# A change to a kernel

A Trainium2 kernel in raw Bass for eight cores. Each change is traced through the code before it is run; then its result is given, and at the end why.

## The inputs

From the reference program:

~~~python
kernel_name = 'mk_seq_preln_d1_jaxref_2048_bbc73f'
def setup_inputs(seed: int = 0):
    np.random.seed(seed)
    _w = jnp.asarray
    def _L0_attn_setup():
        import jax, jax.numpy as jnp
        import numpy as np
        B, T, D_IN, D_OUT = (2, 2048, 2048, 2048)
        N_HEADS, N_KV_HEADS = (32, 8)
        HEAD_DIM = D_OUT // N_HEADS
        N_REP = N_HEADS // N_KV_HEADS
        ROPE_BASE = 10000.0
        def _rope_freqs(head_dim, length, base=ROPE_BASE):
            theta = 1.0 / base ** (jnp.arange(0, head_dim, 2, dtype=jnp.float32) / head_dim)
            pos = jnp.arange(length, dtype=jnp.float32)
            freqs = jnp.outer(pos, theta)
            return (jnp.cos(freqs), jnp.sin(freqs))
        def _apply_rope(x, cos, sin):
            half = x.shape[-1] // 2
            x1, x2 = (x[..., :half], x[..., half:])
            c = cos[None, None, :, :]
            s = sin[None, None, :, :]
            return jnp.concatenate([x1 * c - x2 * s, x2 * c + x1 * s], axis=-1)
        key = jax.random.key(seed)
        ks = jax.random.split(key, 5)
        scale = 1.0 / np.sqrt(D_IN)
        return {'x': jax.random.normal(ks[0], (B, T, D_IN), dtype=jnp.float32), 'Wq': jax.random.normal(ks[1], (D_IN, D_OUT), dtype=jnp.float32) * scale, 'Wk': jax.random.normal(ks[2], (D_IN, N_KV_HEADS * HEAD_DIM), dtype=jnp.float32) * scale, 'Wv': jax.random.normal(ks[3], (D_IN, N_KV_HEADS * HEAD_DIM), dtype=jnp.float32) * scale, 'Wo': jax.random.normal(ks[4], (D_OUT, D_OUT), dtype=jnp.float32) * scale}
    _L0_attn_in = _L0_attn_setup()
    def _L0_ffn_setup():
        import jax, jax.numpy as jnp
        import numpy as np
        SEQ, BS, D, F, E = (1024, 2, 2048, 2048, 8)
        key = jax.random.key(seed)
        ks = jax.random.split(key, 8)
        s = 0.02
        return {'hidden_states': jax.random.normal(ks[0], (SEQ, BS, D), jnp.float32), 'router_w': jax.random.normal(ks[1], (D, E), jnp.float32) * s, 'gate_w': jax.random.normal(ks[2], (E, D, F), jnp.float32) * s, 'up_w': jax.random.normal(ks[3], (E, D, F), jnp.float32) * s, 'down_w': jax.random.normal(ks[4], (E, F, D), jnp.float32) * s, 'shared_gate_w': jax.random.normal(ks[5], (D, F), jnp.float32) * s, 'shared_up_w': jax.random.normal(ks[6], (D, F), jnp.float32) * s, 'shared_down_w': jax.random.normal(ks[7], (F, D), jnp.float32) * s}
    _L0_ffn_in = _L0_ffn_setup()
    _d = {
        "L0_attn_x": _L0_attn_in["x"],
        "L0_attn_Wq": _L0_attn_in["Wq"],
        "L0_attn_Wk": _L0_attn_in["Wk"],
        "L0_attn_Wv": _L0_attn_in["Wv"],
        "L0_attn_Wo": _L0_attn_in["Wo"],
        "L0_ffn_router_w": _L0_ffn_in["router_w"],
        "L0_ffn_gate_w": _L0_ffn_in["gate_w"],
        "L0_ffn_up_w": _L0_ffn_in["up_w"],
        "L0_ffn_down_w": _L0_ffn_in["down_w"],
        "L0_ffn_shared_gate_w": _L0_ffn_in["shared_gate_w"],
        "L0_ffn_shared_up_w": _L0_ffn_in["shared_up_w"],
        "L0_ffn_shared_down_w": _L0_ffn_in["shared_down_w"],
    }
    _x0 = _d["L0_attn_x"]
    _d["L0_attn_x"] = jax.random.normal(jax.random.fold_in(jax.random.key(seed), 1), (2, 4096, 2048), dtype=_x0.dtype)
    del _x0
    return _d
~~~

## The kernel

This version passes the check below. Parts that the changes do not touch are left out, as marked.

~~~python
import contextlib
import numpy as np
import ml_dtypes
import concourse.bass as bass
import concourse.mybir as mybir
from concourse.bass_utils import run_bass_kernel_spmd
F32 = mybir.dt.float32
BF16 = mybir.dt.bfloat16
AF = mybir.ActivationFunctionType
ALU = mybir.AluOpType
AX = mybir.AxisListType
BFNP = ml_dtypes.bfloat16
I32 = mybir.dt.int32
U8 = mybir.dt.uint8
D = 2048
T = 4096
NT = 1024
NDC = 16
NBLK = 8
BT = 512
NPAIR = 16
LAG = 3
NP = 6
KB = 1024
NE = 8
NSB = 15
NSL = NSB * 128
NC1 = 16
NC2 = 8
XLATE = 3
NU = 4
class Mem:
    def __init__(self, nc):
        def din(name, shape, dtype):
            return nc.dram_tensor(name, shape, dtype, kind="ExternalInput").ap()
        self.d_xbt = din("xbt", [D, T], F32)
        self.d_xot = din("xot", [D, NT], F32)
        self.d_wq = din("wq_l", [16, 128, 16, 128], F32)
        self.d_wk = din("wk_l", [128, 16, 512], F32)
        self.d_wv = din("wv_l", [128, 16, 512], F32)
        self.d_wo = din("wo_l", [4, 128, 16, 512], F32)
        self.d_rw = din("rw_l", [128, 128], F32)
        self.d_xtok = din("xtok", [NT, D], F32)
        self.d_wgu = din("wgu_l", [NE, NC1, 128, 4096], F32)
        self.d_wdn = din("wdn_l", [NE, NC2, 128, 4096], F32)
        self.d_sgu = din("sgu_l", [NC1, 128, 4096], F32)
        self.d_sdn = din("sdn_l", [NC2, 128, 4096], F32)
        self.d_id = din("identf", [128, 128], F32)
        self.d_idb = din("identb", [128, 128], BF16)
        self.d_ltri = din("ltri", [128, 128], BF16)
        self.d_tok = din("tokid", [128, 16], I32)
        self.d_rt = din("rotT", [128, 128], BF16)
        self.d_ck = din("crepk", [128, T], BF16)
        self.d_sk = din("srepk", [128, T], BF16)
        self.d_cq = din("crepq", [128, NT], BF16)
        self.d_sq = din("srepq", [128, NT], BF16)
        self.d_msk = din("cmask", [128, 64], BF16)
        self.d_cn = din("consts", [128, 40], F32)
        self.d_y = nc.dram_tensor("y", [NT, D], F32, kind="ExternalOutput").ap()
        def dram(name, shape, dtype):
            return nc.dram_tensor(name, shape, dtype, kind="Internal").ap()
        self.d_xln = dram("xln_dram", [NT, D], BF16)
        self.d_x1 = dram("x1_dram", [128, NC2 * 8 * 256], F32)
        self.d_res = dram("res_dram", [128, NC2 * 8 * 256], F32)
        self.d_slot = dram("slot_dram", [NSL, 2], I32)
        self.d_yc = [dram(f"yc_dram{c}", [NSL, 256], F32) for c in range(NC2)]
        base = (nc.sbuf_base + 31) // 32 * 32
        R0 = base
        R2 = R0 + 32 * KB
        R1 = R2 + 32 * KB
        R3 = R1 + 33 * KB
        R5 = R3 + 32 * KB
        RES = R5 + 13 * KB
        assert RES + 64 * KB <= nc.sbuf_base + nc.sbuf_bytes_remaining
        def at(name, shape, dtype, off):
            return nc.alloc_sbuf_tensor_at(name, shape, dtype, offset=off).ap()
        self.k_sb = at("k_sb", [128, 4 * T], BF16, R0)
        self.v_sb = at("v_sb", [128, 32 * 768], BF16, RES)
        self.xown = [at(f"xown{i}", [128, NDC * 512], BF16, R2 + 16 * KB * i) for i in range(2)]
        self.ctx_sb = at("ctx_sb", [128, NDC * NT], BF16, R3)
        cur = [R5]
        def r5(name, shape, dtype):
            off = (cur[0] + 31) // 32 * 32
            cur[0] = off + shape[1] * (2 if dtype == BF16 else 4)
            assert cur[0] <= R5 + 13 * KB
            return at(name, shape, dtype, off)
        self.consts = r5("consts_sb", [128, 40], F32)
        self.ident = r5("ident_sb", [128, 128], F32)
# ... lines 89 to 128 left out
        self.wo_sb = [at("wo_sb0", [128, NDC * 512], BF16, R2),
                      at("wo_sb1", [128, NDC * 512], BF16, R2 + 16 * KB),
                      at("wo_sb2", [128, NDC * 512], BF16, R0 + 16 * KB),
                      at("wo_sb3", [128, NDC * 512], BF16, RES + 48 * KB)]
        self.xt = [at(f"xt{i}", [128, D], F32, RES + 8 * KB * i) for i in range(3)]
        self.xln = [at(f"xln{i}", [128, D], BF16, W8 + 4 * KB * i) for i in range(2)]
        self.xlnT = at("xlnT", [128, NDC * NT], BF16, R1)
        SM = RES + 24 * KB
        self.bst = at("bst", [128, 24], F32, SM)
        self.mv = at("mv", [128, 2], F32, SM + 128)
        self.sd2 = at("sd2", [128, 1], F32, SM + 160)
        self.nmr = at("nmr", [128, 1], F32, SM + 192)
        self.w8 = at("w8", [128, 8], F32, SM + 224)
        self.mx8 = at("mx8", [128, 1], F32, SM + 256)
        self.cnt = at("cnt", [128, 64], F32, SM + 320)
        self.off = at("off", [128, 72], F32, SM + 640)
        self.nb = at("nb", [128, 8], F32, SM + 960)
        self.bs = at("bs", [128, 8], F32, SM + 1024)
        self.rk = at("rk", [128, 64], F32, SM + 1088)
        self.sl8 = at("sl8", [128, 8], F32, SM + 1408)
        self.ebf = at("ebf", [128, 16], F32, SM + 1472)
        self.places = at("places", [128, 64 * KB], U8, R0)
        self.ring = [self.places[:, 8 * KB * p:8 * KB * (p + 1)].bitcast(BF16) for p in range(8)]
        self.hsT = at("hsT", [128, NC1 * NT], BF16, R3)
        self.s1 = [at("s1_0", [128, 512], BF16, R1 + 32 * KB), r5("s1_1", [128, 512], BF16)]
        self.stg = [at(f"stg{i}", [128, 1024], F32, R1 + 4 * KB * i) for i in range(NU)]
        self.xsT = at("xsT", [128, NDC * NSL], BF16, RES)
        self.xrow = at("xrow", [128, D], BF16, RES + 60 * KB)
        self.hT = at("hT", [128, NC1 * NSL], BF16, R1)
        self.sl = [at(f"sl{i}", [128, 128], F32, W8 + 512 * i) for i in range(4)]
        self.h = [at(f"h{i}", [128, 128], BF16, W8 + 2 * KB + 256 * i) for i in range(4)]
        self.yst = [at(f"yst{i}", [128, 5 * 256], F32, RES + 5 * KB * i) for i in range(3)]
        self.yg = [at(f"yg{i}", [128, 8 * 256], F32, RES + 16 * KB + 8 * KB * i) for i in range(2)]
        self.rs = [at(f"rs{i}", [128, 8 * 256], F32, RES + 32 * KB + 8 * KB * i) for i in range(2)]
        with contextlib.ExitStack() as st:
            def ps(name, shape):
                return st.enter_context(nc.psum_tensor(name, shape, F32)).ap()
            self.ps_k = [ps(f"ps_k{i}", [128, 512]) for i in range(2)]
# ... lines 167 to 170 left out
        with contextlib.ExitStack() as st:
            def ps(name, shape):
                return st.enter_context(nc.psum_tensor(name, shape, F32)).ap()
# ... lines 174 to 176 left out
            self.ps_q = [ps(f"ps_q{i}", [128, 512]) for i in range(2)]
        with contextlib.ExitStack() as st:
            def ps(name, shape, dtype=F32):
                return st.enter_context(nc.psum_tensor(name, shape, dtype)).ap()
            self.ps_w = [ps(f"ps_w{i}", [128, 512]) for i in range(4)]
            self.ps_t = [ps(f"ps_t{i}", [128, 1024], BF16) for i in range(2)]
            self.ps_l = [ps(f"ps_l{i}", [128, 512]) for i in range(2)]
class Sems:
    NAMES = (
        "cn id rt msk ck wk wv x0 x1 x2 init dch "
        "sm sq ssq xc var sd rc kp ka kr kt kd vp ve "
        "wq0 wq1 qp qa qr q34 sc ex mk av cev cs "
        "k2 zero zs wo0 wo1 wo2 wo3 xi0 xi1 xi2 wm xa st rt2 rs2 xl tt xt0 xt1 "
        "x1s0 x1s1 x1s2 xls0 xls1 lg lgr oh rkp scr slt slf eb rwl rwc sca slr xr "
        "si hh da ul0 ul1 ul2 ul3 us0 us1 us2 us3 "
        "rg0 rg1 rg2 rg3 rg4 rg5 rg6 rg7 bk es ev tt2 dmm hv ye ys0 ys1 ys2 "
        "ga0 ga1 rl0 rl1 fa yo0 yo1"
    ).split()
    def __init__(self, nc):
        self.at = {n: nc.alloc_semaphore("s_" + n) for n in self.NAMES}
    def __getitem__(self, name):
        return self.at[name]
def gp_program(e, m, S):
    for n in range(NBLK + 2):
        if n == 1:
            e.dma_start(out=m.wk_sb.rearrange("p (c m) -> p c m", c=NDC), in_=m.d_wk).then_inc(S["wk"], 16)
            e.dma_start(out=m.wv_sb.rearrange("p (c m) -> p c m", c=NDC), in_=m.d_wv).then_inc(S["wv"], 16)
        if n >= 3:
            e.wait_ge(S["vp"], 4 * (n - 2))
        src = m.d_xbt[:, n * BT:(n + 1) * BT] if n < NBLK else m.d_xot[:, (n - NBLK) * BT:(n - NBLK + 1) * BT]
        e.dma_start(out=m.xring[(n + 1) % 3].rearrange("p (c t) -> p c t", c=NDC),
                    in_=src.rearrange("(c p) t -> p c t", p=128)).then_inc(S[f"x{(n + 1) % 3}"], 16)
    e.dma_start(out=m.rw_sb, in_=m.d_rw).then_inc(S["rwl"], 16)
    e.wait_ge(S["vp"], 4 * NBLK)
    for pair in range(NPAIR):
        if pair >= 2:
            e.wait_ge(S["qp"], 2 * (pair - 1))
        e.dma_start(out=m.wqslab[pair % 2].rearrange("p (c m) -> p c m", c=NDC),
                    in_=m.d_wq[pair]).then_inc(S[f"wq{pair % 2}"], 16)
        if pair == 11:
            e.wait_ge(S["sc"], 48 * 8)
            load_wo(e, m, S, 2)
    e.wait_ge(S["qp"], 2 * NPAIR - 1)
    load_wo(e, m, S, 0)
    e.wait_ge(S["qp"], 2 * NPAIR)
    load_wo(e, m, S, 1)
    e.wait_ge(S["cs"], 2 * NPAIR)
    load_wo(e, m, S, 3)
    def shared(k):
        src = m.d_sgu[k] if k < NC1 else m.d_sdn[k - NC1]
        e.dma_start(out=m.ring[k % 8], in_=src).then_inc(S[f"rg{k % 8}"], 16)
    e.wait_ge(S["sc"], 48 * NPAIR)
    shared(0)
    shared(1)
    e.wait_ge(S["wm"], 32)
    for k in range(2, 8):
        shared(k)
    e.wait_ge(S["slt"], 1)
    e.wait_ge(S["scr"], 1)
    e.wait_ge(S["zs"], 16)
    for i in range(8):
        e.indirect_dma_start(m.d_slot, bass.IndirectOffsetOnAxis(ap=m.idx[:, i:i + 1], axis=0),
                             m.pair_sb[:, 2 * i:2 * i + 2], None).then_inc(S["sca"], 16)
    e.wait_ge(S["slr"], 16)
    e.wait_ge(S["xls0"], 64)
    e.wait_ge(S["xls1"], 64)
    for j in range(3):
        e.wait_ge(S[f"x1s{j}"], (48, 48, 32)[j])
    def rows(b):
        if b >= 1:
            e.wait_ge(S["tt"], 16 + 2 * b)
        e.indirect_dma_start(m.xrow, None, m.d_xln,
                             bass.IndirectOffsetOnAxis(ap=m.slot_sb[:, 2 * b:2 * b + 1], axis=0)
                             ).then_inc(S["xr"], 16)
    rows(0)
    for k in range(NC1):
        e.wait_ge(S["rwc"], 2 * (k + 1))
        shared(8 + k)
        if 1 <= k - XLATE + 1 < NSB:
            rows(k - XLATE + 1)
    for b in range(NC1 - XLATE + 1, NSB):
        rows(b)
    for cc in range(NC1 + NC2):
        for ex in range(NE):
            if cc == 0:
                e.wait_ge(S["dmm"], 8 * (ex + 1))
            else:
                e.wait_ge(S["bk"], NSB * (cc - 1) + ex + 8)
            src = m.d_wgu[ex, cc] if cc < NC1 else m.d_wdn[ex, cc - NC1]
            e.dma_start(out=m.ring[ex], in_=src).then_inc(S[f"rg{ex}"], 16)
        if cc > NC1:
            gather_rows(e, m, S, cc - NC1 - 1)
    gather_rows(e, m, S, NC2 - 1)
def load_wo(e, m, S, dc):
    e.dma_start(out=m.wo_sb[dc].rearrange("p (c n) -> p c n", c=NDC), in_=m.d_wo[dc]).then_inc(S[f"wo{dc}"], 16)
def gather_rows(e, m, S, c):
    for j in range(3):
        e.wait_ge(S[f"ys{j}"], 16 * (c + 1))
    if c >= 2:
        e.wait_ge(S[f"yo{c % 2}"], 16 * (c // 2))
    else:
        e.wait_ge(S["bk"], NSB * NC1)
    for i in range(8):
        e.indirect_dma_start(m.yg[c % 2][:, i * 256:(i + 1) * 256], None, m.d_yc[c],
                             bass.IndirectOffsetOnAxis(ap=m.idx[:, i:i + 1], axis=0)
                             ).then_inc(S[f"ga{c % 2}"], 16)
def sp_program(e, m, S):
# ... lines 284 to 290 left out
    for n in range(NBLK + 2):
        if n >= 1:
            e.wait_ge(S["rc"], n)
        if n < NBLK:
            cs, sn = m.d_ck[:, n * BT:(n + 1) * BT], m.d_sk[:, n * BT:(n + 1) * BT]
        else:
            cs, sn = m.d_cq[:, (n - NBLK) * BT:(n - NBLK + 1) * BT], m.d_sq[:, (n - NBLK) * BT:(n - NBLK + 1) * BT]
        e.dma_start(out=m.ck_sb, in_=cs).then_inc(S["ck"], 16)
        e.dma_start(out=m.sk_sb, in_=sn).then_inc(S["ck"], 16)
    e.wait_ge(S["zero"], 1)
    e.dma_start(out=m.d_slot.rearrange("(b p) k -> p b k", p=128),
                in_=m.slot_sb.rearrange("p (b k) -> p b k", k=2)).then_inc(S["zs"], 16)
    e.wait_ge(S["av"], 48 * NPAIR)
    x1v = m.d_x1.rearrange("p (q i f) -> p q i f", q=NC2, i=8)
    def tile_in(i):
        e.dma_start(out=m.xt[i % 3], in_=m.d_xtok[i * 128:(i + 1) * 128, :]).then_inc(S[f"xi{i % 3}"], 16)
    for i in range(3):
        tile_in(i)
    for i in range(8):
        e.wait_ge(S["xa"], 4 * (i + 1))
        e.dma_start(out=x1v[:, :, i, :], in_=m.xt[i % 3].rearrange("p (q f) -> p q f", q=NC2)
                    ).then_inc(S[f"x1s{i % 3}"], 16)
        e.wait_ge(S["xl"], i + 1)
# ... lines 314 to 323 left out
    def half_in(u):
        e.dma_start(out=m.stg[u % NU], in_=m.d_x1[:, u * 1024:(u + 1) * 1024]).then_inc(S[f"ul{u % NU}"], 16)
# ... lines 326 to 333 left out
    for j in range(NU):
        e.wait_ge(S[f"us{j}"], 64)
    e.wait_ge(S["bk"], NSB * NC1)
    yv = m.d_y.rearrange("(i p) d -> p i d", p=128)
    def result(c):
        e.wait_ge(S["fa"], c + 1)
        e.dma_start(out=yv[:, :, c * 256:(c + 1) * 256], in_=m.yg[c % 2].rearrange("p (i f) -> p i f", i=8)
                    ).then_inc(S[f"yo{c % 2}"], 16)
    for c in range(NC2):
# ... lines 343 to 345 left out
        for j in range(3):
            e.wait_ge(S["ye"], NSB * c + 5 * (j + 1))
            e.dma_start(out=m.d_yc[c].rearrange("(b p) f -> p b f", p=128)[:, 5 * j:5 * j + 5, :],
                        in_=m.yst[j].rearrange("p (b f) -> p b f", b=5)).then_inc(S[f"ys{j}"], 16)
# ... lines 350 to 354 left out
def pe_program(e, m, S):
    def mm(out, lhsT, rhs, start, stop):
        return e.matmul(out, lhsT, rhs, start=start, stop=stop, skip_group_check=True)
    def sums(n):
        xb = m.xring[(n + 1) % 3]
        e.wait_ge(S[f"x{(n + 1) % 3}"], 16 * (n // 3 + 1))
        if n >= 1:
            e.wait_ge(S["xc"], n)
        for c in range(NDC):
            i = mm(m.ps_sum, m.ones_w, xb[:, c * BT:(c + 1) * BT], c == 0, c == NDC - 1)
        i.then_inc(S["sm"], 1)
    def squares(n):
        e.wait_ge(S["sq"], n + 1)
        if n >= 1:
            e.wait_ge(S["var"], n)
        for c in range(NDC):
            i = mm(m.ps_ssq, m.ones_w, m.xsq[:, c * BT:(c + 1) * BT], c == 0, c == NDC - 1)
        i.then_inc(S["ssq"], 1)
    def rotate(k):
        e.wait_ge(S["ka"], k + 1)
        if k >= 2:
            e.wait_ge(S["kt"], k - 1)
        mm(m.ps_r[k % 2], m.rt_sb, m.ka_t[k % 2], True, True).then_inc(S["kr"], 1)
    e.wait_ge(S["init"], 1)
    e.wait_ge(S["rt"], 16)
# ... lines 380 to 411 left out
    def q_part(pair, th, c):
        if c == 0:
            if th == 0:
                e.wait_ge(S[f"wq{pair % 2}"], 16 * (pair // 2 + 1))
            if pair >= 1:
                e.wait_ge(S["q34"], 2 * (pair - 1) + th + 1)
        i = mm(m.ps_q[th], m.wqslab[pair % 2][:, c * 128:(c + 1) * 128],
               m.xown[th][:, c * 512:(c + 1) * 512], c == 0, c == NDC - 1)
        if c == NDC - 1:
            i.then_inc(S["qp"], 1)
    def q_rotate(pair, th):
        e.wait_ge(S["qa"], 2 * pair + th + 1)
        mm(m.ps_q[th], m.rt_sb, m.qa, True, True).then_inc(S["qr"], 1)
    e.wait_ge(S["kd"], 4 * NBLK)
    e.wait_ge(S["ve"], 4 * NBLK)
# ... lines 427 to 432 left out
    for pair in range(NPAIR):
        kch = (3 - pair // 4) * T
        qs = m.qslot[pair % 2]
        for qb in range(2):
# ... lines 437 to 440 left out
            for g in range(nk + LAG):
                if g < nk:
                    lo = max(0, 32 * g - 512 * qb)
                    sc = m.ps_sc[n_sc % 2]
                    if n_sc >= 2:
                        e.wait_ge(S["ex"], n_sc - 1)
                    mm(sc[:, lo:512], m.k_sb[0:64, kch + g * 128: kch + (g + 1) * 128],
                       qs[0:64, qb * 512 + lo:(qb + 1) * 512], True, True)
                    mm(sc[:, 512 + lo:1024], m.k_sb[64:128, kch + g * 128: kch + (g + 1) * 128],
                       qs[64:128, qb * 512 + lo:(qb + 1) * 512], True, True).then_inc(S["sc"], 1)
                    n_sc += 1
                a = g - LAG
                if a >= 0:
                    lo = max(0, 32 * a - 512 * qb)
                    P = m.pslot[(first + a) % NP]
# ... lines 456 to 458 left out
                    else:
                        e.wait_ge(S["ex"], first + a + 1)
                    if a == 0 and blk >= 1:
                        e.wait_ge(S["cev"], blk)
# ... lines 463 to 466 left out
                if pair + 1 < NPAIR:
# ... lines 468 to 471 left out
                    if qb == 1 and g == 20:
                        q_rotate(pair + 1, 1)
    def turn(k, src, group):
        if k >= 2:
            e.wait_ge(S[f"xt{k % 2}"], k // 2)
        for j in range(8):
            c = 8 * group + j
            t = e.transpose(m.ps_t[k % 2][:, j * 128:(j + 1) * 128], src[:, c * 128:(c + 1) * 128], m.identb)
        t.then_inc(S["tt"], 1)
    def turn_tile(i):
        e.wait_ge(S["xl"], i + 1)
        turn(2 * i, m.xln[i % 2], 0)
        turn(2 * i + 1, m.xln[i % 2], 1)
    def route_tile(i):
        for j in range(2):
            e.wait_ge(S[f"xt{j}"], i + 1)
        if i >= 2:
            e.wait_ge(S["lgr"], i - 1)
        for c in range(NDC):
            t = mm(m.ps_l[i % 2][:, 0:8], m.xlnT[:, c * NT + i * 128: c * NT + (i + 1) * 128],
                   m.rw_sb[:, c * 8:(c + 1) * 8], c == 0, c == NDC - 1)
        t.then_inc(S["lg"], 1)
    e.wait_ge(S["cs"], 2 * NPAIR)
    e.wait_ge(S["k2"], 48)
    for i in range(8):
        for dc in range(4):
# ... lines 498 to 501 left out
            for c in range(NPAIR):
                t = mm(m.ps_w[dc], m.ctx_sb[:, c * NT + i * 128: c * NT + (i + 1) * 128],
                       m.wo_sb[dc][:, c * 512:(c + 1) * 512], c == 0, c == NPAIR - 1)
            t.then_inc(S["wm"], 1)
        if i >= 1:
            turn_tile(i - 1)
# ... lines 508 to 514 left out
    e.wait_ge(S["oh"], 8)
    mm(m.ps_l[0][:, 0:64], m.ltri, m.ohot, True, True)
    mm(m.ps_l[1][:, 0:64], m.ones_w, m.ohot, True, True).then_inc(S["rkp"], 1)
    def turn_rows(b):
        e.wait_ge(S["xr"], 16 * (b + 1))
        turn(16 + 2 * b, m.xrow, 0)
        turn(17 + 2 * b, m.xrow, 1)
    for k in range(NC1):
        e.wait_ge(S[f"rg{k % 8}"], 16 * (k // 8 + 1))
        w = m.ring[k % 8]
        for th in range(2):
            n = 2 * k + th
            if n >= 2:
                e.wait_ge(S["si"], n - 1)
            else:
                e.wait_ge(S["xa"], 32)
            for c in range(NDC):
                t = mm(m.ps_w[th], w[:, c * 256:c * 256 + 128],
                       m.xlnT[:, c * NT + th * 512: c * NT + (th + 1) * 512], c == 0, c == NDC - 1)
            if n >= 2:
                e.wait_ge(S["hh"], n - 1)
            for c in range(NDC):
                t = mm(m.ps_w[2 + th], w[:, c * 256 + 128:c * 256 + 256],
                       m.xlnT[:, c * NT + th * 512: c * NT + (th + 1) * 512], c == 0, c == NDC - 1)
            t.then_inc(S["rwc"], 1)
        if k >= XLATE:
            turn_rows(k - XLATE)
    e.wait_ge(S["hh"], 2 * NC1)
    for q in range(NC2):
        k = NC1 + q
        e.wait_ge(S[f"rg{k % 8}"], 16 * (k // 8 + 1))
        w = m.ring[k % 8]
        for i in range(8):
            n = 8 * q + i
            if n >= 4:
                e.wait_ge(S["da"], n - 3)
            for f in range(NC1):
                t = mm(m.ps_w[n % 4][:, 0:256], m.hsT[:, f * NT + i * 128: f * NT + (i + 1) * 128],
                       w[:, f * 256:(f + 1) * 256], f == 0, f == NC1 - 1)
            t.then_inc(S["dmm"], 1)
        if NC1 + q - XLATE < NSB:
            turn_rows(NC1 + q - XLATE)
    e.wait_ge(S["eb"], 1)
    place = []
    for b in range(NSB):
        r = e.alloc_register(f"place{b}")
        e.reg_load(r, m.eblk[0:1, b:b + 1])
        place.append(r)
    def block(n, b, rows):
        with e.register(f"at{n}") as r:
            e.reg_mov(r, place[b])
            v = e.snap(r, donate=True, min_val=0, max_val=7 * 16)
            start = e.lower_val(v * 512)
            for c in range(16):
                step = v * 512 + c * 512
                w = m.places[:, bass.ds(step, 512)].bitcast(BF16)
                t = mm(m.ps_w[n % 4][:, 0:256], rows[:, c * NSL + b * 128: c * NSL + (b + 1) * 128], w,
                       c == 0, c == 15)
                e.free_register(bass.RegisterHandle(name=t.ins.ins[0].regref, engine=mybir.EngineType.PE))
                if c > 0:
                    e.free_register(e.lower_val(step))
            e.free_register(start)
        t.then_inc(S["bk"], 1)
    def turn_h(n):
        c, b = n // NSB, n % NSB
        g = 4 * c + b // 4
        if b % 4 == 0:
            if g >= 2:
                e.wait_ge(S["hv"], g - 1)
        e.wait_ge(S["ev"], n + 1)
        t = e.transpose(m.ps_t[g % 2][:, (b % 4) * 128:(b % 4 + 1) * 128], m.h[n % 4], m.identb)
        t.then_inc(S["tt2"], 1)
    e.wait_ge(S["xt0"], 8 + NSB)
    e.wait_ge(S["xt1"], 8 + NSB)
    e.wait_ge(S["da"], 64)
    for cc in range(NC1 + NC2):
        if cc == NC1:
            turn_h(NSB * NC1 - 2)
            turn_h(NSB * NC1 - 1)
            e.wait_ge(S["hv"], 4 * NC1)
        for b in range(NSB):
            n = NSB * cc + b
            if b < NE:
                e.wait_ge(S[f"rg{b}"], 16 * (4 + cc))
            if cc < NC1:
                if n >= 4:
                    e.wait_ge(S["ev"], n - 3)
                block(n, b, m.xsT)
                if n >= 2:
                    turn_h(n - 2)
            else:
                k = n - NSB * NC1
                if k >= 4:
                    e.wait_ge(S["ye"], k - 3)
                block(n, b, m.hT)
def act_program(e, m, S):
    eps = m.consts[0:1, 2:3]
    def squares(n):
        e.wait_ge(S[f"x{(n + 1) % 3}"], 16 * (n // 3 + 1))
        if n >= 1:
            e.wait_ge(S["ssq"], n)
        e.activation(m.xsq, m.xring[(n + 1) % 3], AF.Square).then_inc(S["sq"], 1)
    def root(n):
        e.wait_ge(S["var"], n + 1)
        e.activation(m.rstd, m.rstd, AF.Sqrt, bias=m.consts[:, 2:3]).then_inc(S["sd"], 1)
# ... lines 620 to 639 left out
    def q_copy(pair, th):
        e.wait_ge(S["qp"], 2 * pair + th + 1)
        if 2 * pair + th >= 1:
            e.wait_ge(S["q34"], 2 * pair + th)
        e.copy(m.qa, m.ps_q[th]).then_inc(S["qa"], 1)
    for th in range(2):
        q_copy(0, th)
    n_ex = 0
    for pair in range(NPAIR):
        for qb in range(2):
            for g in range(16 * (qb + 1)):
                lo = max(0, 32 * g - 512 * qb)
                e.wait_ge(S["sc"], n_ex + 1)
                if n_ex >= NP:
                    e.wait_ge(S["av"], n_ex - NP + 1)
                e.activation(m.pslot[n_ex % NP].rearrange("p (h q) -> p h q", h=2)[:, :, lo:512],
                             m.ps_sc[n_ex % 2].rearrange("p (h q) -> p h q", h=2)[:, :, lo:512], AF.Exp,
                             bias=m.consts[:, 0:1]).then_inc(S["ex"], 1)
                n_ex += 1
                if qb == 1 and pair + 1 < NPAIR:
                    if g == 2:
                        q_copy(pair + 1, 0)
# ... lines 662 to 664 left out
    def norm_tile(i):
        e.wait_ge(S["st"], i + 1)
        e.activation(m.sd2, m.mv[:, 1:2], AF.Sqrt, bias=m.consts[:, 2:3]).then_inc(S["rt2"], 1)
        e.wait_ge(S["rs2"], i + 1)
        if i >= 2:
            e.wait_ge(S["tt"], 2 * (i - 1))
            e.wait_ge(S[f"xls{i % 2}"], 16 * (i // 2))
        e.activation(m.xln[i % 2], m.xt[i % 3], AF.Identity, bias=m.nmr, scale=m.sd2).then_inc(S["xl"], 1)
    def copy_tile(i):
        e.wait_ge(S["tt"], 2 * i + 2)
        e.copy(xT3[:, 8:16, i * 128:(i + 1) * 128], m.ps_t[1].rearrange("p (c t) -> p c t", c=8)).then_inc(S["xt1"], 1)
# ... lines 676 to 685 left out
    def copy_rows(b):
        e.wait_ge(S["tt"], 16 + 2 * b + 2)
        e.copy(xs3[:, 8:16, b * 128:(b + 1) * 128], m.ps_t[1].rearrange("p (c t) -> p c t", c=8)
               ).then_inc(S["xt1"], 1)
    for k in range(NC1):
        for th in range(2):
            n = 2 * k + th
            e.wait_ge(S["rwc"], n + 1)
            if n >= 2:
                e.wait_ge(S["hh"], n - 1)
            e.activation(m.s1[th], m.ps_w[th], AF.Silu).then_inc(S["si"], 1)
        if k >= XLATE:
            copy_rows(k - XLATE)
    for b in range(NC1 - XLATE, NSB):
        copy_rows(b)
    score = m.slot_sb.bitcast(F32)
    def copy_h(g):
        c, b0 = g // 4, 4 * (g % 4)
        w = 128 * min(4, NSB - b0)
        e.wait_ge(S["tt2"], NSB * c + b0 + w // 128)
        if g == 0:
            for j in range(NU):
                e.wait_ge(S[f"us{j}"], 64)
        e.copy(m.hT[:, c * NSL + b0 * 128: c * NSL + b0 * 128 + w], m.ps_t[g % 2][:, 0:w]).then_inc(S["hv"], 1)
    def copy_h_after(n):
        b = n % NSB
        if b % 4 == 3 or b == NSB - 1:
            copy_h(4 * (n // NSB) + b // 4)
    e.wait_ge(S["xls0"], 64)
    e.wait_ge(S["xls1"], 64)
    for n in range(NSB * NC1):
        b = n % NSB
        e.wait_ge(S["bk"], n + 1)
        if n >= 4:
            e.wait_ge(S["ev"], n - 3)
        e.activation(m.sl[n % 4], m.ps_w[n % 4][:, 0:128], AF.Silu,
                     scale=score[:, 2 * b + 1:2 * b + 2]).then_inc(S["es"], 1)
        if n >= 2:
            copy_h_after(n - 2)
    copy_h_after(NSB * NC1 - 2)
    copy_h_after(NSB * NC1 - 1)
    for n in range(NSB * NC2):
        c, b = n // NSB, n % NSB
        e.wait_ge(S["bk"], NSB * NC1 + n + 1)
        if c >= 1 and b % 5 == 0:
            e.wait_ge(S[f"ys{b // 5}"], 16 * c)
        e.copy(m.yst[b // 5][:, (b % 5) * 256:(b % 5 + 1) * 256],
               m.ps_w[(NSB * NC1 + n) % 4][:, 0:256]).then_inc(S["ye"], 1)
def dve_program(e, m, S):
    n_ch = 0
    def settle(i):
        nonlocal n_ch
        n_ch += 1
        i.then_inc(S["dch"], 1)
        e.wait_ge(S["dch"], n_ch)
    e.memset(m.ones_w, 1.0).then_inc(S["init"], 1)
    e.memset(m.slot_sb, 0).then_inc(S["zero"], 1)
    e.memset(m.v_sb, 1.0)
    e.wait_ge(S["cn"], 16)
    e.wait_ge(S["id"], 16)
    def centre(n):
        xb = m.xring[(n + 1) % 3].rearrange("p (c t) -> p c t", c=NDC)
        e.wait_ge(S["sm"], n + 1)
        settle(e.tensor_scalar(m.mean, m.ps_sum, m.consts[:, 1:2], None, ALU.mult))
        e.wait_ge(S["sq"], n + 1)
        mean_bc = m.mean.rearrange("p (c t) -> p c t", c=1).to_broadcast([128, NDC, 512])
        e.tensor_tensor(xb, xb, mean_bc, ALU.subtract).then_inc(S["xc"], 1)
    def spread(n):
        e.wait_ge(S["ssq"], n + 1)
        settle(e.tensor_tensor(m.rstd, m.mean, m.mean, ALU.mult))
        i = e.scalar_tensor_tensor(m.rstd, m.ps_ssq, m.consts[:, 1:2], m.rstd, ALU.mult, ALU.subtract)
        i.then_inc(S["var"], 1)
        e.wait_ge(S["sd"], n + 1)
        settle(e.reciprocal(m.rstd, m.rstd))
        e.wait_ge(S["ck"], 32 * (n + 1))
        if n < NBLK:
            e.tensor_tensor(m.crk, m.ck_sb, m.rstd, ALU.mult)
            e.tensor_tensor(m.srk, m.sk_sb, m.rstd, ALU.mult)
            if n >= 2:
                e.wait_ge(S["ve"], 4 * (n - 1))
            for j in range(4):
                i = e.scalar_tensor_tensor(m.rjunk, m.ident, 1.0, m.rstd[:, j * 128:(j + 1) * 128],
                                           ALU.mult, ALU.mult,
                                           accum_out=m.rcol[:, 4 * (n % 2) + j: 4 * (n % 2) + j + 1])
                if j < 3:
                    settle(i)
        else:
            th = n - NBLK
            sl = slice(th * 512, (th + 1) * 512)
            e.tensor_tensor(m.crq[:, sl], m.ck_sb, m.rstd, ALU.mult)
            i = e.tensor_tensor(m.srq[:, sl], m.sk_sb, m.rstd, ALU.mult)
        i.then_inc(S["rc"], 1)
        e.wait_ge(S["rc"], n + 1)
    centre(0)
    spread(0)
    for n in range(NBLK):
        centre(n + 1)
        for kc in range(4):
            k = 4 * n + kc
            e.wait_ge(S["ka"], k + 1)
            if k >= 1:
                e.wait_ge(S["kd"], k)
            e.tensor_tensor(m.kt3, m.ka_t[k % 2], m.crk, ALU.mult)
            e.wait_ge(S["kr"], k + 1)
            e.tensor_tensor(m.kt4, m.ps_r[k % 2], m.srk, ALU.mult).then_inc(S["kt"], 1)
            e.wait_ge(S["kt"], k + 1)
            e.tensor_tensor(m.k_sb[:, (3 - kc) * T + n * BT: (3 - kc) * T + (n + 1) * BT], m.kt3, m.kt4,
                            ALU.add).then_inc(S["kd"], 1)
        e.wait_ge(S["kd"], 4 * (n + 1))
        spread(n + 1)
    centre(NBLK + 1)
    spread(NBLK + 1)
    def q_rope(pair, th):
        sl = slice(th * 512, (th + 1) * 512)
        e.wait_ge(S["qr"], 2 * pair + th + 1)
        if 2 * pair + th >= 1:
            e.wait_ge(S["q34"], 2 * pair + th)
        e.tensor_tensor(m.t3h, m.qa, m.crq[:, sl], ALU.mult)
        settle(e.tensor_tensor(m.t4h, m.ps_q[th], m.srq[:, sl], ALU.mult))
        if pair >= 2:
            e.wait_ge(S["sc"], 48 * (pair - 1) - 32 * (1 - th))
        e.tensor_tensor(m.qslot[pair % 2][:, sl], m.t3h, m.t4h, ALU.add).then_inc(S["q34"], 1)
    def evict(blk):
        qb = blk % 2
        e.wait_ge(S["av"], 48 * (blk // 2) + (16, 48)[qb])
        e.tensor_copy(m.ca[qb], m.ps_ca)
        e.tensor_copy(m.cb[qb], m.ps_cb).then_inc(S["cev"], 1)
    def divide(blk):
        pair, qb = blk // 2, blk % 2
        e.wait_ge(S["cev"], blk + 1)
        if blk >= 1:
            e.wait_ge(S["cs"], blk)
        e.reciprocal(m.rc[0:64, :], m.ca[qb][64:128, :])
        settle(e.reciprocal(m.rc[64:128, :], m.cb[qb][0:64, :]))
        dst = m.ctx_sb[:, pair * NT + qb * 512: pair * NT + (qb + 1) * 512]
        e.tensor_tensor(dst[0:64, :], m.ca[qb][0:64, :], m.rc[0:64, :], ALU.mult)
        e.tensor_tensor(dst[64:128, :], m.cb[qb][64:128, :], m.rc[64:128, :], ALU.mult).then_inc(S["cs"], 1)
    e.wait_ge(S["msk"], 16)
    for th in range(2):
        q_rope(0, th)
    mk2 = m.msk_sb.rearrange("p (h q) -> p h q", h=2)
    for pair in range(NPAIR):
        for qb in range(2):
# ... lines 829 to 838 left out
            for v in range(16):
                n = 48 * pair + (0, 32)[qb] + v
                P = m.pslot[n % NP].rearrange("p (h q) -> p h q", h=2)[:, :, 32 * v:32 * v + 32]
                e.wait_ge(S["ex"], n + 1)
                e.tensor_tensor(P, P, mk2, ALU.mult).then_inc(S["mk"], 1)
                if qb == 1 and v == 6 and pair + 1 < NPAIR:
                    q_rope(pair + 1, 1)
# ... lines 846 to 849 left out
    def copy_tile(i):
        e.wait_ge(S["tt"], 2 * i + 1)
        e.tensor_copy(xT3[:, 0:8, i * 128:(i + 1) * 128], m.ps_t[0].rearrange("p (c t) -> p c t", c=8)
                      ).then_inc(S["xt0"], 1)
    def route_tile(i):
        lg = m.ps_l[i % 2][:, 0:8]
        e.wait_ge(S["lg"], i + 1)
        settle(e.reduce_max(m.gm[:, i:i + 1], lg, axis=AX.X))
        i1 = e.scalar_tensor_tensor(m.w8, lg, m.gm[:, i:i + 1], wts, ALU.is_equal, ALU.mult)
        i1.then_inc(S["lgr"], 1)
        e.wait_ge(S["lgr"], i + 1)
        settle(e.reduce_max(m.mx8, m.w8, axis=AX.X))
        e.tensor_scalar(m.ohot[:, i * 8:(i + 1) * 8], wts, m.mx8, None, ALU.is_equal).then_inc(S["oh"], 1)
        e.wait_ge(S["oh"], i + 1)
    for i in range(8):
        xt = m.xt[i % 3]
        e.wait_ge(S[f"xi{i % 3}"], 16 * (i // 3 + 1))
        for dc in range(4):
            sl = slice(dc * 512, (dc + 1) * 512)
            e.wait_ge(S["wm"], 4 * i + dc + 1)
            e.tensor_tensor(xt[:, sl], m.ps_w[dc], xt[:, sl], ALU.add).then_inc(S["xa"], 1)
            e.wait_ge(S["xa"], 4 * i + dc + 1)
            t = e.bn_stats(m.bst[:, dc * 6:(dc + 1) * 6], xt[:, sl])
        settle(t)
        e.bn_aggr(m.mv, m.bst).then_inc(S["st"], 1)
        e.wait_ge(S["rt2"], i + 1)
        settle(e.reciprocal(m.sd2, m.sd2))
        e.scalar_tensor_tensor(m.nmr, m.mv[:, 0:1], m.consts[:, 5:6], m.sd2, ALU.mult, ALU.mult).then_inc(S["rs2"], 1)
        if i >= 1:
            copy_tile(i - 1)
# ... lines 880 to 889 left out
    e.memset(m.bs, 0.0)
    e.memset(m.ebf, 0.0)
    settle(e.tensor_copy(m.cnt, m.ps_l[1][:, 0:64]))
    for i in range(8):
        settle(e.tensor_tensor(m.off[:, 8 * i + 8:8 * i + 16], m.off[:, 8 * i:8 * i + 8],
                               m.cnt[:, 8 * i:8 * i + 8], ALU.add))
    for k in range(1, 8):
        settle(e.scalar_tensor_tensor(m.nb, m.off[:, 64:72], m.consts[:, 16 + k:17 + k], m.nb,
                                      ALU.is_gt, ALU.add))
    for ex in range(7):
        settle(e.tensor_tensor(m.bs[:, ex + 1:ex + 2], m.bs[:, ex:ex + 1], m.nb[:, ex:ex + 1], ALU.add))
    settle(e.tensor_tensor(m.rk, m.rk, m.off[:, 0:64], ALU.add))
    rk3 = m.rk.rearrange("p (i x) -> p i x", i=8)
    settle(e.tensor_scalar(m.nb, m.bs, m.consts[:, 17:18], None, ALU.mult))
    settle(e.tensor_tensor(rk3, rk3, m.nb.rearrange("p (i x) -> p i x", i=1).to_broadcast([128, 8, 8]), ALU.add))
    settle(e.tensor_tensor(m.rk, m.rk, m.ohot, ALU.mult))
    settle(e.reduce_sum(m.sl8, rk3, axis=AX.X))
    e.tensor_copy(m.idx, m.sl8).then_inc(S["slt"], 1)
    for ex in range(NE):
        settle(e.scalar_tensor_tensor(m.ebf, m.consts[:, 24:40], m.bs[:, ex:ex + 1], m.ebf, ALU.is_ge, ALU.add))
    settle(e.tensor_scalar(m.ebf, m.ebf, 16.0, -16.0, ALU.mult, ALU.add))
    e.tensor_copy(m.eblk, m.ebf).then_inc(S["eb"], 1)
    xs3 = m.xsT.rearrange("p (c t) -> p c t", c=NDC)
    def copy_rows(b):
        e.wait_ge(S["tt"], 16 + 2 * b + 1)
        e.tensor_copy(xs3[:, 0:8, b * 128:(b + 1) * 128], m.ps_t[0].rearrange("p (c t) -> p c t", c=8)
                      ).then_inc(S["xt0"], 1)
    for k in range(NC1):
        for th in range(2):
            n = 2 * k + th
            e.wait_ge(S["si"], n + 1)
            e.tensor_tensor(m.hsT[:, k * NT + th * 512: k * NT + (th + 1) * 512], m.s1[th], m.ps_w[2 + th],
                            ALU.mult).then_inc(S["hh"], 1)
        if k >= XLATE:
            copy_rows(k - XLATE)
    for n in range(64):
        u = n // 4
        r = m.stg[u % NU][:, (n % 4) * 256:(n % 4 + 1) * 256]
        if n % 4 == 0:
            e.wait_ge(S[f"ul{u % NU}"], 16 * (u // NU + 1))
        e.wait_ge(S["dmm"], n + 1)
        e.tensor_tensor(r, m.ps_w[n % 4][:, 0:256], r, ALU.add).then_inc(S["da"], 1)
        if n % 8 == 7 and NC1 + n // 8 - XLATE < NSB:
            copy_rows(NC1 + n // 8 - XLATE)
    score = m.slot_sb.bitcast(F32)
    e.wait_ge(S["xls0"], 64)
    e.wait_ge(S["xls1"], 64)
    for n in range(NSB * NC1):
        b = n % NSB
        e.wait_ge(S["es"], n + 1)
        if n >= 4:
            e.wait_ge(S["tt2"], n - 3)
        e.scalar_tensor_tensor(m.h[n % 4], m.ps_w[n % 4][:, 128:256], score[:, 2 * b + 1:2 * b + 2],
                               m.sl[n % 4], ALU.mult, ALU.mult).then_inc(S["ev"], 1)
    for c in range(NC2):
        e.wait_ge(S[f"ga{c % 2}"], 128 * (c // 2 + 1))
        e.wait_ge(S[f"rl{c % 2}"], 16 * (c // 2 + 1))
        e.tensor_tensor(m.yg[c % 2], m.yg[c % 2], m.rs[c % 2], ALU.add).then_inc(S["fa"], 1)
def build_program():
    nc = bass.Bass("TRN2", target_bir_lowering=False)
    m = Mem(nc)
    S = Sems(nc)
    with nc.Block() as blk:
        @blk.sync
        def _(e):
            sp_program(e, m, S)
        @blk.gpsimd
        def _(e):
            gp_program(e, m, S)
        @blk.tensor
        def _(e):
            pe_program(e, m, S)
        @blk.scalar
        def _(e):
            act_program(e, m, S)
        @blk.vector
        def _(e):
            dve_program(e, m, S)
    return nc
_PROG = None
def _get_prog():
    global _PROG
    if _PROG is None:
        _PROG = build_program()
    return _PROG
def _rope_tables():
    theta = (1.0 / (np.float32(10000.0) **
                    (np.arange(0, 64, 2, dtype=np.float32) / np.float32(64.0))))
    pos = np.arange(T, dtype=np.float32)
    fr = np.outer(pos, theta).astype(np.float32)
    return np.cos(fr), np.sin(fr)
def _slab4(w):
    return np.ascontiguousarray(
        w.reshape(16, 128, 16, 128).transpose(2, 1, 0, 3))
def kernel(L0_attn_x, L0_attn_Wq, L0_attn_Wk, L0_attn_Wv, L0_attn_Wo,
# ... lines 985 to 989 left out
    crepk = np.tile(cosf.T, (4, 1)).astype(BFNP)
    srepk = np.tile(sinf.T, (4, 1)).astype(BFNP)
    ident = np.eye(128, dtype=np.float32)
    R = np.zeros((128, 128), dtype=np.float32)
# ... lines 994 to 1003 left out
    consts = np.tile(row, (128, 1))
# ... lines 1005 to 1019 left out
    def gate_up(g, u):
        both = np.stack([np.asarray(g, np.float32).reshape(-1, 16, 128, NC1, 128),
                         np.asarray(u, np.float32).reshape(-1, 16, 128, NC1, 128)], axis=4)
        return np.ascontiguousarray(both.transpose(0, 3, 2, 1, 4, 5)).reshape(-1, NC1, 128, 4096)
    def down(w):
        return np.ascontiguousarray(np.asarray(w, np.float32).reshape(-1, 16, 128, NC2, 256)
                                    .transpose(0, 3, 2, 1, 4)).reshape(-1, NC2, 128, 4096)
# ... lines 1027 to 1031 left out
    for c in range(8):
# ... lines 1033 to 1036 left out
        crepq = np.tile(cosf[own].T, (4, 1)).astype(np.float32) / 8.0
        srepq = np.tile(sinf[own].T, (4, 1)).astype(np.float32) / 8.0
        sarr = np.arange(128)[:, None]
        qarr = np.arange(32)[None, :]
        cmask = np.tile((sarr <= 4 * qarr + jj).astype(np.float32), (1, 2))
# ... lines 1042 to 1057 left out
~~~

## The check

Each version is built for the chip and then run in the instruction-level simulator with its race detector on. The run must end, and the outputs must be finite and agree with the reference within bounds. A version can fail by a data race, a semaphore race, a deadlock, NaN or inf, wrong values, a read of memory that it has not written, or a refusal by the build. The simulator fills memory that was never written with NaN and refuses most reads of bytes that still belong to an earlier tile.

## Change 1, to the kernel above

~~~diff
--- before.py
+++ after.py
@@ -11,7 +11,6 @@
 AX = mybir.AxisListType
 BFNP = ml_dtypes.bfloat16
 I32 = mybir.dt.int32
-U8 = mybir.dt.uint8
 D = 2048
 T = 4096
 NT = 1024
@@ -29,6 +28,16 @@
 NC2 = 8
 XLATE = 3
 NU = 4
+CAST_PAIR = 5
+N_CAST = 6 + CAST_PAIR * (NPAIR - 1) + 3 + 6 + NC1
+N_CAST1 = N_CAST - NE * NC2
+CASTS = [(cc, ex) for cc in range(NC1) for ex in sorted((0, 4, 2, 6, 1, 5, 3, 7)[
+    :N_CAST1 * (cc + 1) // NC1 - N_CAST1 * cc // NC1])]
+CASTS += [(cc, ex) for cc in range(NC1, NC1 + NC2) for ex in range(NE)]
+assert len(CASTS) == N_CAST
+CAST_AT = {c: k for k, c in enumerate(CASTS)}
+def loads(cc, ex):
+    return sum((k, ex) in CAST_AT for k in range(cc + 1))
 class Mem:
     def __init__(self, nc):
         def din(name, shape, dtype):
@@ -62,6 +71,7 @@
         self.d_xln = dram("xln_dram", [NT, D], BF16)
         self.d_x1 = dram("x1_dram", [128, NC2 * 8 * 256], F32)
         self.d_res = dram("res_dram", [128, NC2 * 8 * 256], F32)
+        self.d_cast = [dram(f"cast_dram{k}", [128, 4096], BF16) for k in range(N_CAST)]
         self.d_slot = dram("slot_dram", [NSL, 2], I32)
         self.d_yc = [dram(f"yc_dram{c}", [NSL, 256], F32) for c in range(NC2)]
         base = (nc.sbuf_base + 31) // 32 * 32
@@ -147,8 +157,9 @@
         self.rk = at("rk", [128, 64], F32, SM + 1088)
         self.sl8 = at("sl8", [128, 8], F32, SM + 1408)
         self.ebf = at("ebf", [128, 16], F32, SM + 1472)
-        self.places = at("places", [128, 64 * KB], U8, R0)
-        self.ring = [self.places[:, 8 * KB * p:8 * KB * (p + 1)].bitcast(BF16) for p in range(8)]
+        self.places = at("places", [128, 8 * 4096], BF16, R0)
+        self.places_at = R0
+        self.ring = [self.places[:, 4096 * p:4096 * (p + 1)] for p in range(8)]
         self.hsT = at("hsT", [128, NC1 * NT], BF16, R3)
         self.s1 = [at("s1_0", [128, 512], BF16, R1 + 32 * KB), r5("s1_1", [128, 512], BF16)]
         self.stg = [at(f"stg{i}", [128, 1024], F32, R1 + 4 * KB * i) for i in range(NU)]
@@ -189,7 +200,7 @@
         "k2 zero zs wo0 wo1 wo2 wo3 xi0 xi1 xi2 wm xa st rt2 rs2 xl tt xt0 xt1 "
         "x1s0 x1s1 x1s2 xls0 xls1 lg lgr oh rkp scr slt slf eb rwl rwc sca slr xr "
         "si hh da ul0 ul1 ul2 ul3 us0 us1 us2 us3 "
-        "rg0 rg1 rg2 rg3 rg4 rg5 rg6 rg7 bk es ev tt2 dmm hv ye ys0 ys1 ys2 "
+        "rg0 rg1 rg2 rg3 rg4 rg5 rg6 rg7 hg0 hg1 hg2 hg3 hg4 hg5 hg6 hg7 cast0 cast1 bk es ev tt2 dmm hv ye ys0 ys1 ys2 "
         "ga0 ga1 rl0 rl1 fa yo0 yo1"
     ).split()
     def __init__(self, nc):
@@ -197,6 +208,15 @@
     def __getitem__(self, name):
         return self.at[name]
 def gp_program(e, m, S):
+    n_cast = 0
+    def cast():
+        nonlocal n_cast
+        cc, ex = CASTS[n_cast]
+        if n_cast >= 2:
+            e.wait_ge(S[f"cast{n_cast % 2}"], 16 * (n_cast // 2))
+        src = m.d_wgu[ex, cc] if cc < NC1 else m.d_wdn[ex, cc - NC1]
+        e.dma_start(out=m.d_cast[n_cast], in_=src).then_inc(S[f"cast{n_cast % 2}"], 16)
+        n_cast += 1
     for n in range(NBLK + 2):
         if n == 1:
             e.dma_start(out=m.wk_sb.rearrange("p (c m) -> p c m", c=NDC), in_=m.d_wk).then_inc(S["wk"], 16)
@@ -206,6 +226,8 @@
         src = m.d_xbt[:, n * BT:(n + 1) * BT] if n < NBLK else m.d_xot[:, (n - NBLK) * BT:(n - NBLK + 1) * BT]
         e.dma_start(out=m.xring[(n + 1) % 3].rearrange("p (c t) -> p c t", c=NDC),
                     in_=src.rearrange("(c p) t -> p c t", p=128)).then_inc(S[f"x{(n + 1) % 3}"], 16)
+        if 3 <= n < 9:
+            cast()
     e.dma_start(out=m.rw_sb, in_=m.d_rw).then_inc(S["rwl"], 16)
     e.wait_ge(S["vp"], 4 * NBLK)
     for pair in range(NPAIR):
@@ -216,10 +238,17 @@
         if pair == 11:
             e.wait_ge(S["sc"], 48 * 8)
             load_wo(e, m, S, 2)
+        if pair >= 1:
+            for j in range(CAST_PAIR):
+                e.wait_ge(S["sc"], 48 * (pair - 1) + 8 * j + 1)
+                cast()
     e.wait_ge(S["qp"], 2 * NPAIR - 1)
     load_wo(e, m, S, 0)
     e.wait_ge(S["qp"], 2 * NPAIR)
     load_wo(e, m, S, 1)
+    for j in range(3):
+        e.wait_ge(S["sc"], 48 * (NPAIR - 1) + 8 * j + 1)
+        cast()
     e.wait_ge(S["cs"], 2 * NPAIR)
     load_wo(e, m, S, 3)
     def shared(k):
@@ -228,6 +257,9 @@
     e.wait_ge(S["sc"], 48 * NPAIR)
     shared(0)
     shared(1)
+    for i in range(6):
+        e.wait_ge(S["wm"], 4 * (i + 1))
+        cast()
     e.wait_ge(S["wm"], 32)
     for k in range(2, 8):
         shared(k)
@@ -252,12 +284,15 @@
     for k in range(NC1):
         e.wait_ge(S["rwc"], 2 * (k + 1))
         shared(8 + k)
+        cast()
         if 1 <= k - XLATE + 1 < NSB:
             rows(k - XLATE + 1)
     for b in range(NC1 - XLATE + 1, NSB):
         rows(b)
     for cc in range(NC1 + NC2):
         for ex in range(NE):
+            if (cc, ex) in CAST_AT:
+                continue
             if cc == 0:
                 e.wait_ge(S["dmm"], 8 * (ex + 1))
             else:
@@ -560,20 +595,23 @@
         r = e.alloc_register(f"place{b}")
         e.reg_load(r, m.eblk[0:1, b:b + 1])
         place.append(r)
+    at = e.alloc_register("step_at")
+    whole = e.lower_ap(m.places[:, 0:256])
     def block(n, b, rows):
-        with e.register(f"at{n}") as r:
-            e.reg_mov(r, place[b])
-            v = e.snap(r, donate=True, min_val=0, max_val=7 * 16)
-            start = e.lower_val(v * 512)
-            for c in range(16):
-                step = v * 512 + c * 512
-                w = m.places[:, bass.ds(step, 512)].bitcast(BF16)
-                t = mm(m.ps_w[n % 4][:, 0:256], rows[:, c * NSL + b * 128: c * NSL + (b + 1) * 128], w,
-                       c == 0, c == 15)
-                e.free_register(bass.RegisterHandle(name=t.ins.ins[0].regref, engine=mybir.EngineType.PE))
-                if c > 0:
-                    e.free_register(e.lower_val(step))
-            e.free_register(start)
+        e.reg_mov(at, place[b])
+        for c in range(16):
+            w = mybir.RegisterAccessPattern(ap=[[8 * 4096, 128], [1, 256]], dtype=BF16,
+                                            memsetref=whole.memsetref, regref=at.name,
+                                            is_regloc_offset=False, reg_ap_offset=at.name,
+                                            const_ap_offset=0, const_sub_tensor_id=0)
+            x = e.lower_ap(rows[:, c * NSL + b * 128: c * NSL + (b + 1) * 128])
+            out = e.lower_ap(m.ps_w[n % 4][:, 0:256])
+            t = e.add_instruction(mybir.InstMatmult(
+                name=e.bass.get_next_instruction_name(), ins=[w, x], outs=[out],
+                start_tensor_calc=c == 0, stop_tensor_calc=c == 15,
+                tile_size=(128, 128), tile_position=(0, 0), bass_skip_group_check=True))
+            if c < 15:
+                e.reg_add(at, at, 512)
         t.then_inc(S["bk"], 1)
     def turn_h(n):
         c, b = n // NSB, n % NSB
@@ -595,7 +633,10 @@
         for b in range(NSB):
             n = NSB * cc + b
             if b < NE:
-                e.wait_ge(S[f"rg{b}"], 16 * (4 + cc))
+                if (cc, b) in CAST_AT:
+                    e.wait_ge(S[f"hg{b}"], 16 * loads(cc, b))
+                else:
+                    e.wait_ge(S[f"rg{b}"], 16 * (4 + cc - loads(cc, b)))
             if cc < NC1:
                 if n >= 4:
                     e.wait_ge(S["ev"], n - 3)
@@ -711,11 +752,21 @@
         b = n % NSB
         if b % 4 == 3 or b == NSB - 1:
             copy_h(4 * (n // NSB) + b // 4)
+    def load_cast(cc, ex):
+        if (cc, ex) in CAST_AT:
+            e.dma_start(out=m.ring[ex], in_=m.d_cast[CAST_AT[cc, ex]]).then_inc(S[f"hg{ex}"], 16)
+    e.wait_ge(S["cast0"], 16 * ((N_CAST + 1) // 2))
+    e.wait_ge(S["cast1"], 16 * (N_CAST // 2))
+    for ex in range(NE):
+        e.wait_ge(S["dmm"], 8 * (ex + 1))
+        load_cast(0, ex)
     e.wait_ge(S["xls0"], 64)
     e.wait_ge(S["xls1"], 64)
     for n in range(NSB * NC1):
         b = n % NSB
         e.wait_ge(S["bk"], n + 1)
+        if b >= 7:
+            load_cast(n // NSB + 1, b - 7)
         if n >= 4:
             e.wait_ge(S["ev"], n - 3)
         e.activation(m.sl[n % 4], m.ps_w[n % 4][:, 0:128], AF.Silu,
@@ -727,6 +778,8 @@
     for n in range(NSB * NC2):
         c, b = n // NSB, n % NSB
         e.wait_ge(S["bk"], NSB * NC1 + n + 1)
+        if b >= 7 and c + 1 < NC2:
+            load_cast(NC1 + c + 1, b - 7)
         if c >= 1 and b % 5 == 0:
             e.wait_ge(S[f"ys{b // 5}"], 16 * c)
         e.copy(m.yst[b // 5][:, (b % 5) * 256:(b % 5 + 1) * 256],
@@ -907,7 +960,7 @@
     e.tensor_copy(m.idx, m.sl8).then_inc(S["slt"], 1)
     for ex in range(NE):
         settle(e.scalar_tensor_tensor(m.ebf, m.consts[:, 24:40], m.bs[:, ex:ex + 1], m.ebf, ALU.is_ge, ALU.add))
-    settle(e.tensor_scalar(m.ebf, m.ebf, 16.0, -16.0, ALU.mult, ALU.add))
+    settle(e.tensor_scalar(m.ebf, m.ebf, 8.0 * KB, float(m.places_at - 8 * KB), ALU.mult, ALU.add))
     e.tensor_copy(m.eblk, m.ebf).then_inc(S["eb"], 1)
     xs3 = m.xsT.rearrange("p (c t) -> p c t", c=NDC)
     def copy_rows(b):
~~~

### Trace

1. Diff in order.
 - `U8` goes. `N_CAST`, `CASTS`, `CAST_AT` and `loads` come.
 - DRAM buffers `d_cast[k]` are added, [128, 4096] BF16 each.
 - `places` becomes BF16 [128, 32768] at `R0`; `ring` is sliced from it; `places_at` is added.
 - Semaphores hg0-7, cast0 and cast1 are added.
 - The gpsimd program gets `cast()` at five sites, and its expert loop skips the entries of `CAST_AT`.
 - PE `block` uses one register, `step_at`, and a hand-built matmul.
 - The PE weight wait splits into hg and rg.
 - ACT gets `load_cast`, called at three sites.
 - DVE scales `ebf` to byte addresses.

2. Counts. `N_CAST` = 6 + 5*15 + 3 + 6 + 16 = 106, and `N_CAST1` = 106 - 64 = 42. The slice takes 42*(cc+1)//16 - 42*cc//16: cc=0 gives 2, experts 0 and 4; cc=1 gives 5-2 = 3, experts 0, 2 and 4. These telescope to 42, and the 64 down entries make 106. Calls: n=3..8 gives 6, pairs 1..15 give 75, then 3, 6 and 16, again 106. No `CASTS[n_cast]` overruns and every `d_cast` is written.

3. Semaphore supply. The old names total 111 and ten are added, giving 121. The Trainium skill's overview gives 256 on the core, of which some are reserved, so there is likely room.

4. Cast DMA legality. It is fp32 DRAM to BF16 DRAM, issued by gpsimd. The Trainium skill's DMA page says a casting DMA must be issued from GpSimd, and this one is. The ACT load moves BF16 to BF16, a plain copy, which is legal on that queue. Both sides are [128, 4096].

5. Can cast semaphores be met by mixed increments? Cast 2 waits cast0 >= 16, cast 3 waits cast1 >= 16, and cast 105 waits cast1 >= 16*52. Each semaphore therefore has one DMA in flight. ACT waits cast0 and cast1 >= 16*53, both full totals. Every `d_cast` write has landed before the first ACT read.

6. Do the new gpsimd waits starve anything? At pair p the last cast waits sc >= 48*(p-1)+33, which delays wq[p+1]. Attention pair p-1 computes Q for pair p from wq[p], issued earlier in the same trip. Its scores do not need wq[p+1], so sc advances. At p=1, sc >= 1 needs pair 0's Q, whose slab is issued, and all x blocks are already issued. At p=15 the wait is 705, inside pair 14. The next three wait up to 737 of 768, with all slabs loaded; wo3 was already behind cs >= 32. The six after `shared(1)` wait wm 4..24, after all wo loads. Beside the attention context, the `k2` and router-weight loads and the transposes and routing of earlier tiles, those tiles need only wo, xt and the normalisation, none from later gpsimd work. The sixteen sit behind the existing rwc wait and add only an earlier cast's completion.

7. ACT start. ACT reaches the cast waits after copy_rows(14). `rows(14)` follows all sixteen casts in gpsimd's order, so the casts are already issued. Then dmm >= 8*(ex+1): shared slab k=16+ex occupies ring[ex], and dmm reaches 8*(ex+1) when its last tile is done. The write to ring[0] or ring[4] therefore follows its last PE read, and PE had waited on the slab's rg load. PE's down phase needs DVE's da and the copies of rows up to 14, which ACT has completed. No cycle.

8. ACT reloads. At n = 15*cc+b with b >= 7 ACT has bk >= n+1; ex = b-7, so bk >= 15*cc+ex+8, exactly gpsimd's threshold for chunk cc+1. For n=7 it loads (1,0) after eight blocks; n=14 tests (1,7); n=239 loads (16,7). In the second loop n=7 loads (17,0), and c=6, b=14 loads (23,7). The guard `c + 1 < NC2` stops there. All of chunk 16 comes from cc=15 in the first loop, so no down load is missed.

9. Does PE wait on ACT while ACT waits on PE? Block 15*(cc+1) waits hg0, issued at ACT n=15*cc+7. Block (cc+1,7) needs ACT at n=15*cc+14, whose bk comes from a previous block. ACT's `copy_h_after(n-2)` needs turn_h(n-2), issued right after block(n). For n=15*cc+14, PE runs turn_h(n-2) before the next chunk's wait. At chunk 16 the last two turns precede the waits, and ACT's loads precede its last copy_h calls. The order is acyclic.

10. PE weight counts. rg[b] has three shared loads, then cc+1-loads direct ones: 16*(4+cc-loads), as written. hg[b] is 16*loads. For expert 0, cc=0: loads=1, hg0 >= 16. For expert 1, cc=0: loads=0, rg1 >= 64. For cc=23 the eight chunks 16..23 count on hg. Mixed ACT and gpsimd writes to one ring slot are ordered through PE's load wait and bk.

11. gpsimd after the skip. From cc=16 it only gathers. `gather_rows` keeps its ys waits, bk >= 240 for c<2 and yo later, so no ordering was lost with the skipped bk waits.

12. Addresses. ebf counts experts with bs <= b, 1..8. ebf*8192 + R0 - 8192 gives R0 + 8192*place, exact in fp32. A place is 4096 BF16 = 8192 bytes, matching `ring`. The register steps 512 bytes = 256 BF16 per c, fifteen times, ending at +7680, so the last read fills the place. The old arithmetic in units of 512 gave the same bytes. Partition step 32768 elements is one row, as the skill's SBUF page requires.

13. Instruction. The old `t.ins.ins[0].regref` was the register operand, hence moving weights are ins[0]; `ins=[w, x]` keeps that. The flags are start at c=0 and stop at c=15; output [128,256] fp32 is 1 KiB, within one bank. Does reg_add disturb an earlier matmul? The add and the matmuls are on one sequencer, and the operand address is fetched as each instruction is read. Whether regref plus reg_ap_offset encodes an absolute address cannot be settled from the printed code; `is_regloc_offset=False` and the rescaled eblk agree with that reading.

14. Partly left out: act_program, build_program, kernel, sp_program. The riskiest access is the register-addressed read of `places`, closed by `8.0 * KB, float(m.places_at - 8 * KB)` with `e.reg_add(at, at, 512)`. The forecast is a pass, with residual doubt about the hand-built matmul at the builder.

Verdict before the run: it passes the check (chance of passing: 84 in 100).

### Result

The version passed the check.

## Why change 1 passed

A near version failed with a semaphore race:

~~~text
SemaphoreRace: Pool (I-400) waits for semaphore $194 s_cast >= 16, which can be met by Pool (I-394) (incremented it to 16) and also by Pool (I-397) (incremented it to 32): on hardware the wait may pass after either.
~~~

From that version to this one:

~~~diff
--- before.py
+++ after.py
@@ -37,4 +37,6 @@
 assert len(CASTS) == N_CAST
 CAST_AT = {c: k for k, c in enumerate(CASTS)}
+def loads(cc, ex):
+    return sum((k, ex) in CAST_AT for k in range(cc + 1))
 class Mem:
     def __init__(self, nc):
@@ -199,5 +201,5 @@
         "x1s0 x1s1 x1s2 xls0 xls1 lg lgr oh rkp scr slt slf eb rwl rwc sca slr xr "
         "si hh da ul0 ul1 ul2 ul3 us0 us1 us2 us3 "
-        "rg0 rg1 rg2 rg3 rg4 rg5 rg6 rg7 cast bk es ev tt2 dmm hv ye ys0 ys1 ys2 "
+        "rg0 rg1 rg2 rg3 rg4 rg5 rg6 rg7 hg0 hg1 hg2 hg3 hg4 hg5 hg6 hg7 cast0 cast1 bk es ev tt2 dmm hv ye ys0 ys1 ys2 "
         "ga0 ga1 rl0 rl1 fa yo0 yo1"
     ).split()
@@ -212,7 +214,7 @@
         cc, ex = CASTS[n_cast]
         if n_cast >= 2:
-            e.wait_ge(S["cast"], 16 * (n_cast - 1))
+            e.wait_ge(S[f"cast{n_cast % 2}"], 16 * (n_cast // 2))
         src = m.d_wgu[ex, cc] if cc < NC1 else m.d_wdn[ex, cc - NC1]
-        e.dma_start(out=m.d_cast[n_cast], in_=src).then_inc(S["cast"], 16)
+        e.dma_start(out=m.d_cast[n_cast], in_=src).then_inc(S[f"cast{n_cast % 2}"], 16)
         n_cast += 1
     for n in range(NBLK + 2):
@@ -632,5 +634,8 @@
             n = NSB * cc + b
             if b < NE:
-                e.wait_ge(S[f"rg{b}"], 16 * (4 + cc))
+                if (cc, b) in CAST_AT:
+                    e.wait_ge(S[f"hg{b}"], 16 * loads(cc, b))
+                else:
+                    e.wait_ge(S[f"rg{b}"], 16 * (4 + cc - loads(cc, b)))
             if cc < NC1:
                 if n >= 4:
@@ -750,6 +755,7 @@
     def load_cast(cc, ex):
         if (cc, ex) in CAST_AT:
-            e.dma_start(out=m.ring[ex], in_=m.d_cast[CAST_AT[cc, ex]]).then_inc(S[f"rg{ex}"], 16)
-    e.wait_ge(S["cast"], 16 * N_CAST)
+            e.dma_start(out=m.ring[ex], in_=m.d_cast[CAST_AT[cc, ex]]).then_inc(S[f"hg{ex}"], 16)
+    e.wait_ge(S["cast0"], 16 * ((N_CAST + 1) // 2))
+    e.wait_ge(S["cast1"], 16 * (N_CAST // 2))
     for ex in range(NE):
         e.wait_ge(S["dmm"], 8 * (ex + 1))
~~~

The place most likely to break is the throttle in `cast()`, which lets two casting DMAs run at once. `e.wait_ge(S[f"cast{n_cast % 2}"], 16 * (n_cast // 2))` keeps it right. Even casts count on cast0 and odd ones on cast1, so cast 2 waits for cast 0 alone, and each semaphore has one DMA in flight. The 106 casts split 53 and 53, and ACT waits 16*53 on each before it reads any `d_cast`.

The near version ran one `cast` semaphore with `e.wait_ge(S["cast"], 16 * (n_cast - 1))`. Its third cast waited for 16 while casts 0 and 1 were both in flight. The message names that wait: I-400, which I-394 or I-397 could meet. The Trainium skill's DMA page gives the same rule: one semaphore per in-flight slot, because a second DMA's engine completions can fill the count. That wait only throttled; ACT's `16 * N_CAST` was the full total, so what the near version would do on a chip is not run.

The same edit splits hg from rg, so that gpsimd and ACT loads count on separate semaphores. No message shows what a shared rg would have raised; not run. Slot reuse is safe because `load_cast(n // NSB + 1, b - 7)` follows `bk` >= n+1, gpsimd's old threshold.

The trace in hindsight. The forecast was right. Step 5 decided it: cast 2 waits on cast0 alone, cast 105 on cast1 >= 16*52, and both totals are 16*53. Step 14 is false in its list of what is left out: `build_program` is printed whole, while lines of `Mem`, `pe_program` and `dve_program` are left out too. Recounted: 6+75+3+6+16 = 106 casts, 111+10 = 121 semaphores, 705 and 737 for the sc waits, 7680 for the last step.

Step 13 rested on a guess that the operand address is "fetched as each instruction is read", and left the absolute-address encoding open. The pass settles both for the build and the simulator, not for a chip. Step 6's "need only wo, xt and the normalisation" leans on the output-projection loop, whose lines are partly left out.

To carry over. When a change keeps several DMAs in flight behind a counted wait, check at every wait that each increment the wait does not count is ordered after the wait or after the increments it counts; a wait may then count several DMAs in flight, as `ck` does with `32 * (n + 1)`.
